# A change to a kernel

A Trainium2 kernel in raw Bass. Each change is traced through the code before it is run; then its result is given, and at the end why.

## The inputs

From the reference program:

~~~python
kernel_name = 'mk_adaln_d1_jaxref_r8_941446'
_drawn_inputs = setup_inputs
def setup_inputs(seed: int=0):
    np.random.seed(seed)
    _w = jnp.asarray
    def _L0_attn_setup():
        import jax, jax.numpy as jnp
        import numpy as np
        B, S, D, DV = (1, 512, 128, 128)
        key = jax.random.key(seed)
        kq, kk, kv, ks, kp = jax.random.split(key, 5)
        return {'q': jax.random.normal(kq, (B, S, D), dtype=jnp.float32), 'k': jax.random.normal(kk, (B, S, D), dtype=jnp.float32), 'v': jax.random.normal(kv, (B, S, DV), dtype=jnp.float32), 'scale_factor': jax.random.normal(ks, (1,), dtype=jnp.float32), 'dropout_p': jax.random.uniform(kp, (1,), dtype=jnp.float32)}
    _L0_attn_in = _L0_attn_setup()
    def _L0_ffn_setup():
        import jax, jax.numpy as jnp
        import numpy as np
        from jax import lax
        D = 128
        H = 512
        E = 8
        TOPK = 2
        key = jax.random.key(seed)
        ks = jax.random.split(key, 7)
        s = 0.02
        return {'x': jax.random.normal(ks[0], (2, 256, D), dtype=jnp.float32), 'W1': jax.random.normal(ks[1], (E, D, H), dtype=jnp.float32) * s, 'b1': jnp.zeros((E, H), dtype=jnp.float32), 'W2': jax.random.normal(ks[2], (E, H, D), dtype=jnp.float32) * s, 'b2': jnp.zeros((E, D), dtype=jnp.float32), 'Wr': jax.random.normal(ks[3], (D, E), dtype=jnp.float32) * s, 'br': jnp.zeros((E,), dtype=jnp.float32)}
    _L0_ffn_in = _L0_ffn_setup()
    _L0_c = _w((lambda *s: np.random.randn(*s).astype(np.float32) * 0.05)(4, 128))
    _L0_wmod = _w((lambda *s: np.random.randn(*s).astype(np.float32) * 0.05)(128, 6 * 128) * 128 ** (-0.5))
    _d = {'L0_attn_q': _L0_attn_in['q'], 'L0_attn_k': _L0_attn_in['k'], 'L0_attn_v': _L0_attn_in['v'], 'L0_attn_scale_factor': _L0_attn_in['scale_factor'], 'L0_attn_dropout_p': _L0_attn_in['dropout_p'], 'L0_ffn_W1': _L0_ffn_in['W1'], 'L0_ffn_b1': _L0_ffn_in['b1'], 'L0_ffn_W2': _L0_ffn_in['W2'], 'L0_ffn_b2': _L0_ffn_in['b2'], 'L0_ffn_Wr': _L0_ffn_in['Wr'], 'L0_ffn_br': _L0_ffn_in['br'], 'L0_c': _L0_c, 'L0_wmod': _L0_wmod}
    _x0 = _d['L0_attn_q']
    _d['L0_attn_q'] = jax.random.normal(jax.random.fold_in(jax.random.key(seed), 1), (4, 1024, 128), dtype=_x0.dtype)
    del _x0
    return _d
def setup_inputs(seed=0):
    import zlib
    import numpy as np
    out = dict(_drawn_inputs(seed))
    spreads = {'L0_ffn_b1': (0.0, 0.8), 'L0_ffn_b2': (0.0, 0.5), 'L0_ffn_br': (0.0, 0.47)}
    factors = {'L0_ffn_W1': 6.13, 'L0_ffn_W2': 5.546, 'L0_ffn_Wr': 3.745}
    for name, (base, spread) in spreads.items():
        noise = np.random.default_rng([zlib.crc32(name.encode()), seed]).standard_normal(out[name].shape)
        drawn = base * np.exp(spread * noise) if base else spread * noise
        out[name] = jnp.asarray(drawn.astype(out[name].dtype))
    for name, factor in factors.items():
        out[name] = (out[name] * factor).astype(out[name].dtype)
    return out
~~~

## The kernel

This version passes the check below.

~~~python
from contextlib import ExitStack
import concourse.bass as bass
from concourse import mybir
ALU = mybir.AluOpType
ACT = mybir.ActivationFunctionType
F32 = mybir.dt.float32
F32R = mybir.dt.float32r
AX_X = mybir.AxisListType.X
P = 128
TG = 4
GT = TG * P
SPLIT = 2
def adaln_block(nc, q, k, v, W1, b1, W2, b2, Wr, br, c, wmod, out):
    B, S, D = q.shape
    T = k.shape[1]
    E, _, H = W1.shape
    MODS = wmod.shape[1] // D
    KC = T // P
    HC = H // P
    NT = B * S // P
    NG = NT // TG
    GB = NG // B
    STEP = S // 4
    EPS = 1e-5
    R = E * HC + E + B
    HB = HC // 2
    EW = 2
    NW = 2 * (E // EW)
    GS = 4
    SA, CA, GA, SB, CB, GBM = range(6)
    assert D == P and T == GT and GB == 2 and MODS == 6 and KC == 4 and H == GT and E == 8
    with ExitStack() as ctx:
        def sb(name, shape, dt=F32):
            return ctx.enter_context(nc.sbuf_tensor(name, shape, dt))
        def sem(name):
            return ctx.enter_context(nc.semaphore(name))
        x_sb = sb("x_sb", [P, NT, D])
        w1hi = sb("w1hi", [P, E, H], F32R)
        w1lo = sb("w1lo", [P, E, H], F32R)
        w2hi = sb("w2hi", [P, E, HC * D], F32R)
        w2lo = sb("w2lo", [P, E, HC * D], F32R)
        h2hi = sb("h2hi", [P, 2 * GT], F32R)
        h2lo = sb("h2lo", [P, 2 * GT], F32R)
        wraw = sb("wraw", [P, 2, EW, H])
        gel = sb("gel", [P, 2, HC, GT])
        sphi = sb("sphi", [P, 2, HC, GT], F32R)
        splo = sb("splo", [P, 2, HC, GT], F32R)
        wm_sb = gel[:, 0, 0:2, :].rearrange("p a b -> p (a b)")[:, 0:MODS * D]
        ks = gel[:, 1, :, :].rearrange("p b (n d) -> p b n d", d=D)
        kT = sb("kT", [P, B * T])
        k_sb = sb("k_sb", [P, KC, D])
        v_sb = sb("v_sb", [P, KC * D])
        vg = sb("vg", [P, B * KC * D])
        pt = sb("pt", [P, KC, GT])
        probs = sb("probs", [P, 2, T])
        xh = sb("xh", [P, 2, TG, D])
        ht = sb("ht", [P, GT])
        h2 = sb("h2", [P, GT])
        acc = sb("acc", [P, GT])
        msk = sb("msk", [P, 2, GT])
        outT = sb("outT", [P, GT])
        gbc = sb("gbc", [P, GS, GT])
        gT = sb("gT", [E, GT])
        ident = sb("ident", [P, P])
        rows = outT[0:R, 0:P]
        ga_raw, ga_abs, ga_sign = acc, msk[:, 0, :], msk[:, 1, :]
        cols = sb("cols", [P, R])
        sil = sb("sil", [P, 3, B])
        mod = sb("mod", [P, MODS, B])
        gsgn = sb("gsgn", [P, 2, B])
        mod_g = sb("mod_g", [P, MODS, NG])
        xk = sb("xk", [B * KC, D])
        xkh = sb("xkh", [B * KC, D])
        kst = sb("kst", [B * KC, 6])
        kmv = sb("kmv", [B * KC, 4])
        kfac = sb("kfac", [P, B, KC])
        wr_sb = sb("wr_sb", [P, E])
        br_sb = sb("br_sb", [P, E])
        st = sb("st", [P, 2, TG, 6])
        mv = sb("mv", [P, 2, TG, 2])
        veps = sb("veps", [P, 2, TG])
        rstd = sb("rstd", [P, 2, TG])
        mhalf = sb("mhalf", [P, TG])
        warm = sb("warm", [P, 2])
        nmax = sb("nmax", [P, TG])
        rsum = sb("rsum", [P, TG])
        rinv = sb("rinv", [P, TG])
        lg = sb("lg", [P, TG, E])
        top = sb("top", [P, TG, 8])
        dlt = sb("dlt", [P, TG, E])
        keep = sb("keep", [P, TG, E])
        ex = sb("ex", [P, TG, E])
        em = sb("em", [P, TG, E])
        esum = sb("esum", [P, TG])
        einv = sb("einv", [P, TG])
        wgt = sb("wgt", [P, TG, E])
        b1c = cols[:, 0:E * HC]
        b2c = cols[:, E * HC:E * HC + E]
        cc = cols[:, E * HC + E:R]
        ps = [ctx.enter_context(nc.psum_tensor(f"ps{i}", [P, GT], F32)) for i in range(8)]
        ps_u, ps_o, ps_s, ps_x = ps[0:4], ps[4], ps[5:7], ps[7]
        ps_k, ps_rows, ps_kfac, ps_mod, ps_ga = ps[0:4], ps[4], ps[5], ps[6], ps[4]
        def first(g):
            return isinstance(g, int) and g == 0
        def scores_bank(n, t):
            return (ps_s[0], ps_s[1], ps_o, ps_u[0])[t] if isinstance(n, int) and n < 2 else ps_s[t % 2]
        def sums_bank(n):
            return ps_u[1] if first(n) else ps_x
        ONE = 1
        rows_in, xk_in, wm_in, k_in, v_in, router_in = map(sem, (
            "rows_in", "xk_in", "wm_in", "k_in", "v_in", "router_in"))
        x_in = [sem(f"x_in{i}") for i in range(B)]
        w_in = [sem(f"w_in{i}") for i in range(NW)]
        names = """zeroed ident_ready rows_T cols_ready cexp c1 crec sil_ready mod_ps mod_copied
            mod_ready mod_step modg_ready k_stat k_aggr k_var k_rstd xkh_ready kfac_ps kfac_ready ks_ready
            ks_ps kT_ready ga_ps ga_copied ga_step vg_ready w_hi w1_split w2_split""".split()
        names += """stat1 aggr1 var1 rstd1 xhat1 ht_ps ht_ready scores_ready nmax_ready exp_done pt_ps pt_ready
            pv_done x2_done rinv_ready stat2 aggr2 var2 rstd2 xhat2 h2_ps h2_ready h2_split
            log_ps lg_ready top_ready dlt_ready keep_ready ex_ready em_ready esum_ready einv_ready
            wgt_ready gT_ps gT_ready""".split()
        s = {n: sem(n) for n in names}
        names = "u_ready gel_ready sp_hi sp_ready o_ready gated added outT_done fin_ps y_done out_done".split()
        m = {n: sem("moe_" + n) for n in names}
        gbc_in = [sem(f"gbc_in{i}") for i in range(GS)]
        x_dram = q.rearrange("b s d -> (b s) d").rearrange("(n p) d -> p n d", p=P)
        xk_dram = q.rearrange("b (j r) d -> (b j) r d", r=STEP)[:, 0, :]
        out_dram = out.rearrange("b s d -> (b s) d").rearrange("(n p) d -> p n d", p=P)
        k_dram = k[0].rearrange("(n p) d -> p n d", p=P)
        v_dram = v[0].rearrange("(n p) d -> p n d", p=P)
        w1_dram = W1.rearrange("e d h -> d e h")
        w2_dram = W2.rearrange("e (c p) d -> p e c d", p=P)
        def piece(w1, w2, i):
            return (w1, w2)[i % 2][:, EW * (i // 2):EW * (i // 2 + 1), :]
        raw = [wraw[:, 0, :, :], wraw[:, 1, :, :], gbc[:, 0:EW, :], gbc[:, EW:GS, :], msk[:, :, :],
               wraw[:, 0, :, :], wraw[:, 1, :, :], wraw[:, 0, :, :]]
        RAW_WAIT = {4: (s["ga_step"], 4),
                    5: (s["w1_split"], 1), 6: (s["w2_split"], 1), 7: (s["w2_split"], 3)}
        def wait_all(eng, loaded, value, *counted):
            counted = [(of, n if isinstance(n, int) else eng.to_reg(n)) for of, n in counted]
            eng.wait_ge(loaded, value)
            for of, n in counted:
                eng.wait_ge(of, n)
        def slot_cols(t, g):
            if isinstance(g, int):
                return t[:, (g % 2) * GT:(g % 2 + 1) * GT]
            return t[:, bass.ts(g % 2, GT)]
        def batch_cols(t, g, width):
            b = g // GB if isinstance(g, int) else g >> (GB - 1)
            return t[:, b * width:(b + 1) * width] if isinstance(g, int) else t[:, bass.ts(b, width)]
        def group_tiles(g):
            return slice(g * TG, (g + 1) * TG) if isinstance(g, int) else bass.ts(g, TG)
        def col_of(mo, g):
            return mod_g[:, mo, g:g + 1] if isinstance(g, int) else mod_g[:, mo, bass.ds(g, 1)]
        def rounds(eng, do):
            do(0, before=False, att=True, inp=True, soft=False)
            with eng.Fori(1, NG - 2) as g:
                do(g, before=True, att=True, inp=True)
            do(NG - 2, before=True, att=True, inp=False)
            do(NG - 1, before=True, att=False, inp=False)
        with nc.Block() as block:
            @block.sync
            def _(sp):
                sp.dma_start(rows[0:E * HC, :], b1.rearrange("e (c p) -> (e c) p", p=P)).then_inc(rows_in, 16)
                sp.dma_start(rows[E * HC:E * HC + E, :], b2).then_inc(rows_in, 16)
                sp.dma_start(rows[E * HC + E:R, :], c).then_inc(rows_in, 16)
                def load_x(i):
                    t = slice(NT // B * i, NT // B * (i + 1))
                    sp.dma_start(x_sb[:, t, :], x_dram[:, t, :]).then_inc(x_in[i], 16)
                def load_w(i):
                    if i in RAW_WAIT:
                        sp.wait_ge(*RAW_WAIT[i])
                    e0 = EW * (i // 2)
                    dst = raw[i]
                    if i % 2 == 0:
                        sp.dma_start(dst, w1_dram[:, e0:e0 + EW, :]).then_inc(w_in[i], 16)
                    else:
                        for j in range(EW):
                            sp.dma_start(dst[:, j, :].rearrange("p (c d) -> p c d", c=HC),
                                         w2_dram[:, e0 + j, :, :]).then_inc(w_in[i], 16)
                load_x(0)
                for i in range(4):
                    load_w(i)
                load_x(1)
                for i in range(4, NW - 1):
                    load_w(i)
                for i in range(2, B):
                    load_x(i)
                def broadcast(g, e):
                    if e == 0:
                        sp.wait_ge(s["gT_ready"], g + 1)
                    if first(g) and e < GS:
                        sp.wait_ge(s["w1_split" if e < EW else "w2_split"], 2)
                    else:
                        sp.wait_ge(m["gated"], E * g + e - GS + 1)
                    sp.dma_start(gbc[:, e % GS, :], gT[e:e + 1, :].unsqueeze(1).to_broadcast([1, P, GT])).then_inc(gbc_in[e % GS], 16)
                def store(g):
                    sp.wait_ge(m["y_done"], g + 1)
                    sp.dma_start(out_dram[:, group_tiles(g), :], x_sb[:, group_tiles(g), :]).then_inc(m["out_done"], 16)
                def round_(g, before, att, inp, soft=True):
                    soft = soft and att
                    for e in range(E):
                        broadcast(g, e)
                        if first(g) and e == GS - 1:
                            load_w(NW - 1)
                    if before:
                        store(g - 1)
                rounds(sp, round_)
                store(NG - 1)
                sp.wait_ge(m["out_done"], 16 * NG)
            @block.gpsimd
            def _(pool):
                pool.memset(mhalf[:, :], -0.5).then_inc(s["zeroed"], 1)
                pool.memset(ident[:, :], 0.0).then_inc(s["zeroed"], 1)
                pool.wait_ge(s["zeroed"], 2)
                pool.affine_select(out=ident[:, :], in_=ident[:, :], compare_op=ALU.not_equal, fill=1.0,
                                   base=0, pattern=[[-1, P]], channel_multiplier=1).then_inc(s["ident_ready"], 1)
                pool.wait_ge(s["k_var"], 1)
                pool.tensor_tensor(kmv[:, 3:4], kmv[:, 2:3], mhalf[0:B * KC, 0:1], ALU.pow).then_inc(s["k_rstd"], 1)
                def root(which, n):
                    pool.wait_ge(s[f"var{which}"], n + 1)
                    pool.tensor_tensor(rstd[:, which - 1, :], veps[:, which - 1, :], mhalf[:, :],
                                       ALU.pow).then_inc(s[f"rstd{which}"], 1)
                def split_w1(i):
                    pool.wait_ge(s["w_hi"], 2 * i + 1)
                    pool.tensor_tensor(piece(w1lo, w2lo, 2 * i), raw[2 * i], piece(w1hi, w2hi, 2 * i).bitcast(F32),
                                       ALU.subtract).then_inc(s["w1_split"], 1)
                def split_input(n):
                    pool.wait_ge(s["h2_ready"], n + 1)
                    pool.tensor_tensor(slot_cols(h2lo, n), h2[:, :], slot_cols(h2hi, n).bitcast(F32),
                                       ALU.subtract).then_inc(s["h2_split"], 1)
                def add(g, e):
                    pool.wait_ge(m["gated"], E * g + e + 1)
                    if e > 1:
                        pool.wait_ge(m["added"], (E - 1) * g + e - 1)
                    pool.tensor_tensor(acc[:, :], acc[:, :], msk[:, e % 2, :], ALU.add).then_inc(m["added"], 1)
                def scale_out(g):
                    wait_all(pool, s["modg_ready"], 1, (m["added"], (E - 1) * (g + 1)), (m["fin_ps"], ONE + g))
                    pool.tensor_tensor(outT[:, :], acc[:, :], col_of(GBM, g).to_broadcast([P, GT]), ALU.mult).then_inc(m["outT_done"], 1)
                root(1, 0)
                pool.wait_ge(v_in, 16)
                pool.wait_ge(s["ga_step"], 4)
                for b in range(B):
                    pool.tensor_tensor(vg[:, b * KC * D:(b + 1) * KC * D].rearrange("p (n d) -> p n d", d=D),
                                       v_sb[:, :].rearrange("p (n d) -> p n d", d=D),
                                       ga_raw[:, b * D:(b + 1) * D].unsqueeze(1).to_broadcast([P, KC, D]),
                                       ALU.mult).then_inc(s["vg_ready"], 1)
                root(1, 1)
                split_w1(0)
                root(2, 0)
                split_input(0)
                for i in range(1, NW // 2):
                    split_w1(i)
                def round_(g, before, att, inp, soft=True):
                    soft = soft and att
                    for e in range(E):
                        if e == 2 and inp:
                            root(1, g + 2)
                        if e == 3 and att:
                            root(2, g + 1)
                        if e == 5 and att:
                            split_input(g + 1)
                        if e > 0:
                            add(g, e)
                    scale_out(g)
                rounds(pool, round_)
            @block.tensor
            def _(pe):
                pe.sem_inc(m["fin_ps"], ONE)
                pe.wait_ge(s["ident_ready"], 1)
                pe.wait_ge(rows_in, 48)
                pe.transpose(ps_rows[:, 0:R], rows, ident[0:R, 0:R]).then_inc(s["rows_T"], 1)
                pe.wait_ge(s["xkh_ready"], 1)
                pe.transpose(ps_kfac[:, 0:B * KC], xkh[:, :], ident[0:B * KC, 0:B * KC]).then_inc(s["kfac_ps"], 1)
                pe.wait_ge(s["sil_ready"], 1)
                pe.wait_ge(wm_in, 16)
                for mo in range(MODS):
                    mm = pe.matmul(ps_mod[:, mo * B:(mo + 1) * B], wm_sb[:, mo * D:(mo + 1) * D], sil[:, 2, :],
                                   start=True, stop=True)
                mm.then_inc(s["mod_ps"], 1)
                for b in range(B):
                    mm = pe.matmul(ps_ga[:, b * D:(b + 1) * D], sil[:, 2, b:b + 1].to_broadcast([P, P]),
                                   wm_sb[:, GA * D:(GA + 1) * D], start=True, stop=True)
                mm.then_inc(s["ga_ps"], 1)
                def turn(to, of):
                    for t in range(TG):
                        mm = pe.transpose(to[:, t * P:(t + 1) * P], of[:, t, :], ident[:, :])
                    return mm
                def turn_keys(b):
                    pe.wait_ge(s["ks_ready"], b + 1)
                    turn(ps_k[b], ks[:, b, :, :]).then_inc(s["ks_ps"], 1)
                def turn_input(n):
                    pe.wait_ge(s["xhat1"], n + 1)
                    if isinstance(n, int) and n == 1:
                        pe.wait_ge(s["pt_ready"], TG)
                    elif not first(n):
                        pe.wait_ge(s["lg_ready"], n)
                    turn(ps_x, xh[:, 0, :, :]).then_inc(s["ht_ps"], 1)
                def scores(n, t):
                    if t == 0:
                        pe.wait_ge(s["ht_ready"], n + 1)
                    if t >= 2 and not (isinstance(n, int) and n < 2):
                        pe.wait_ge(s["exp_done"], TG * n + t - 1)
                    pe.matmul(scores_bank(n, t)[:, :], ht[:, t * P:(t + 1) * P], batch_cols(kT, n, T),
                              start=True, stop=True).then_inc(s["scores_ready"], 1)
                def turn_probs(n, t):
                    pe.wait_ge(s["exp_done"], TG * n + t + 1)
                    if isinstance(n, int) and n == 1 and t < 3:
                        pe.wait_ge(*((s["ht_ready"], 2), (s["h2_ready"], 1), (s["lg_ready"], 1))[t])
                    elif t > 0:
                        pe.wait_ge(s["pt_ready"], TG * n + t)
                    elif not first(n):
                        pe.wait_ge(s["gT_ready"], n)
                    turn(ps_x, probs[:, t % 2, :].rearrange("p (c n) -> p c n", c=KC)).then_inc(s["pt_ps"], 1)
                def sums(n, tiles=range(TG)):
                    pe.wait_ge(s["pt_ready"], TG * n + tiles[-1] + 1)
                    if isinstance(n, int) and n == 1:
                        pe.wait_ge(s["gT_ready"], 1)
                    for t in tiles:
                        for j in range(KC):
                            mm = pe.matmul(sums_bank(n)[:, t * P:(t + 1) * P], pt[:, j, t * P:(t + 1) * P],
                                           batch_cols(vg, n, KC * D)[:, j * D:(j + 1) * D], start=(j == 0), stop=(j == KC - 1))
                    if tiles[-1] == TG - 1:
                        mm.then_inc(s["pv_done"], 1)
                def turn_input2(n, result):
                    pe.wait_ge(s["xhat2"], n + 1)
                    if first(n):
                        pe.wait_ge(s["pt_ready"], TG + 1)
                    if result:
                        pe.wait_ge(m["y_done"], n - 1)
                    turn(ps_x, xh[:, 1, :, :]).then_inc(s["h2_ps"], 1)
                def logits(n):
                    pe.wait_ge(s["h2_ready"], n + 1)
                    if first(n):
                        pe.wait_ge(s["pt_ready"], TG + 2)
                    for t in range(TG):
                        mm = pe.matmul(ps_x[:, t * E:(t + 1) * E], h2[:, t * P:(t + 1) * P], wr_sb[:, :],
                                       start=True, stop=True)
                    mm.then_inc(s["log_ps"], 1)
                def turn_gates(n, inp):
                    pe.wait_ge(s["wgt_ready"], n + 1)
                    if first(n):
                        pe.wait_ge(s["pt_ready"], 2 * TG)
                    else:
                        pe.wait_ge(*(s["ht_ready"], n + 2) if inp else (s["lg_ready"], n + 1))
                    for t in range(TG):
                        mm = pe.transpose(ps_x[0:E, t * P:(t + 1) * P], wgt[:, t, :], ident[:, :])
                    mm.then_inc(s["gT_ps"], 1)
                def turn_out(g, free, count):
                    pe.wait_ge(m["outT_done"], g + 1)
                    pe.wait_ge(free, count)
                    for t in range(TG):
                        mm = pe.transpose(ps_x[:, t * P:(t + 1) * P], outT[:, t * P:(t + 1) * P], ident[:, :])
                    mm.then_inc(m["fin_ps"], 1)
                def up(g, e):
                    if first(g) and e % EW == 0:
                        pe.wait_ge(s["w1_split"], e // EW + 1)
                    if e == 0:
                        pe.wait_ge(s["h2_split"], g + 1)
                    for j in range(HC):
                        if not (first(g) and e == 0):
                            pe.wait_ge(m["gel_ready"], HC * (E * g + e - 1) + j + 1)
                        w = slice(j * P, (j + 1) * P)
                        pe.matmul(ps_u[j][:, :], w1lo[:, e, w], slot_cols(h2hi, g), start=True, stop=False)
                        pe.matmul(ps_u[j][:, :], w1hi[:, e, w], slot_cols(h2lo, g), start=False, stop=False)
                        pe.matmul(ps_u[j][:, :], w1hi[:, e, w], slot_cols(h2hi, g), start=False, stop=True).then_inc(m["u_ready"], 1)
                def down(g, e):
                    i = E * g + e
                    if first(g) and e % EW == 0:
                        pe.wait_ge(s["w2_split"], e // EW + 1)
                    if not (first(g) and e == 0):
                        pe.wait_ge(m["gated"], i)
                    for j in range(HC):
                        if j % HB == 0:
                            pe.wait_ge(m["sp_ready"], 2 * i + j // HB + 1)
                        w, at = slice(j * P, (j + 1) * P), e % 2
                        pe.matmul(ps_o[:, :], w2lo[:, e, w], sphi[:, at, j, :], start=(j == 0), stop=False)
                        pe.matmul(ps_o[:, :], w2hi[:, e, w], splo[:, at, j, :], start=False, stop=False)
                        mm = pe.matmul(ps_o[:, :], w2hi[:, e, w], sphi[:, at, j, :], start=False, stop=(j == HC - 1))
                    mm.then_inc(m["o_ready"], 1)
                turn_input(0)
                turn_keys(0)
                pe.wait_ge(s["kT_ready"], 1)
                pe.wait_ge(s["ga_copied"], 1)
                for tile in range(TG):
                    scores(0, tile)
                turn_probs(0, 0)
                turn_keys(1)
                turn_probs(0, 1)
                turn_keys(2)
                turn_probs(0, 2)
                turn_keys(3)
                pe.wait_ge(s["kT_ready"], 2)
                pe.wait_ge(s["vg_ready"], B)
                sums(0, range(0, 2))
                turn_probs(0, 3)
                sums(0, range(2, 3))
                sums(0, range(3, 4))
                turn_input(1)
                for tile in range(TG):
                    scores(1, tile)
                turn_probs(1, 0)
                turn_input2(0, False)
                turn_probs(1, 1)
                pe.wait_ge(router_in, 32)
                logits(0)
                turn_probs(1, 2)
                turn_probs(1, 3)
                pe.wait_ge(s["kT_ready"], B)
                up(0, 0)
                def round_(g, before, att, inp, soft=True):
                    soft = soft and att
                    n = g + 1
                    for e in range(E):
                        if e == 0:
                            turn_gates(g, att)
                        if soft:
                            if e == 0:
                                scores(n, 0)
                                scores(n, 1)
                            if e == 1:
                                turn_probs(n, 0)
                                scores(n, 2)
                            if e == 2:
                                turn_probs(n, 2)
                        if att:
                            if e == 3:
                                sums(n)
                            if e == 5:
                                turn_input2(n, before)
                            if e == 7 and inp:
                                turn_input(n + 1)
                        if e == 4 and before:
                            turn_out(g - 1, *((s["x2_done"], n + 1) if att else (s["gT_ready"], NG)))
                        if e < E - 1:
                            up(g, e + 1)
                        elif att:
                            up(n, 0)
                        if soft:
                            if e == 1:
                                turn_probs(n, 1)
                                scores(n, 3)
                            if e == 2:
                                turn_probs(n, 3)
                        if att and e == 5:
                            logits(n)
                        down(g, e)
                rounds(pe, round_)
                turn_out(NG - 1, m["y_done"], NG - 1)
            @block.scalar
            def _(act):
                act.dma_start(xk[:, :], xk_dram).then_inc(xk_in, 16)
                act.dma_start(wm_sb, wmod).then_inc(wm_in, 16)
                def table(func, at):
                    act.activation(warm[:, at:at + 1], mhalf[:, 0:1], func)
                act.wait_ge(s["zeroed"], 1)
                table(ACT.Exp, 0)
                act.dma_start(k_sb[:, :, :], k_dram).then_inc(k_in, 16)
                act.dma_start(v_sb[:, :].rearrange("p (n d) -> p n d", d=D), v_dram).then_inc(v_in, 16)
                act.dma_start(wr_sb[:, :], Wr).then_inc(router_in, 16)
                act.dma_start(br_sb[:, :], br.rearrange("(a e) -> a e", a=1).broadcast_to([P, E])).then_inc(router_in, 16)
                act.wait_ge(s["cols_ready"], 1)
                act.activation(sil[:, 0, :], cc, ACT.Exp, scale=-1.0).then_inc(s["cexp"], 1)
                def input_T(n):
                    wait_all(act, s["modg_ready"], 1, (s["ht_ps"], n + 1), *([] if first(n) else [(s["scores_ready"], TG * n)]))
                    act.activation(ht[:, :], ps_x[:, :], ACT.Identity, bias=col_of(SA, n),
                                   scale=col_of(CA, n)).then_inc(s["ht_ready"], 1)
                def exps(n, t):
                    if t == 0 and not first(n):
                        act.wait_ge(s["rinv_ready"], n)
                    act.wait_ge(s["nmax_ready"], TG * n + t + 1)
                    act.activation(probs[:, t % 2, :], scores_bank(n, t)[:, :], ACT.Exp, bias=nmax[:, t:t + 1],
                                   accum_out=rsum[:, t:t + 1]).then_inc(s["exp_done"], 1)
                def probs_T(n, t):
                    act.wait_ge(s["pt_ps"], TG * n + t + 1)
                    act.activation(pt[:, :, t * P:(t + 1) * P], ps_x[:, :].rearrange("p (c n) -> p c n", c=KC),
                                   ACT.Copy).then_inc(s["pt_ready"], 1)
                def input2_T(n):
                    wait_all(act, s["modg_ready"], 1, (s["h2_ps"], n + 1), *([] if first(n) else [(s["h2_split"], n)]))
                    act.activation(h2[:, :], ps_x[:, :], ACT.Identity, bias=col_of(SB, n), scale=col_of(CB, n))
                    act.activation(slot_cols(h2hi, n), ps_x[:, :], ACT.Identity, bias=col_of(SB, n),
                                   scale=col_of(CB, n)).then_inc(s["h2_ready"], 1)
                def gate_exp(n):
                    act.wait_ge(s["dlt_ready"], n + 1)
                    if not first(n):
                        act.wait_ge(s["em_ready"], n)
                    act.activation(ex[:, :, :], dlt[:, :, :], ACT.Exp).then_inc(s["ex_ready"], 1)
                def gates_T(n):
                    act.wait_ge(s["gT_ps"], n + 1)
                    if not first(n):
                        for i in range(GS):
                            act.wait_ge(gbc_in[i], 16 * (E // GS) * n)
                    act.activation(gT[:, :], ps_x[0:E, :], ACT.Copy).then_inc(s["gT_ready"], 1)
                def hi_w(i):
                    act.wait_ge(w_in[i], 16 if i % 2 == 0 else 16 * EW)
                    act.activation(piece(w1hi, w2hi, i), raw[i],
                                   ACT.Copy).then_inc(s["w_hi"], 1)
                def keys_T(b):
                    act.wait_ge(s["ks_ps"], b + 1)
                    act.activation(kT[:, b * T:(b + 1) * T], ps_k[b][:, :], ACT.Copy).then_inc(s["kT_ready"], 1)
                def gelus(g, e):
                    i = E * g + e
                    for j in range(HC):
                        act.wait_ge(m["u_ready"], HC * i + j + 1)
                        if j % HB == 0 and not (first(g) and e < 2):
                            act.wait_ge(m["sp_ready"], 2 * (i - 2) + j // HB + 1)
                        n = e * HC + j
                        act.activation(gel[:, e % 2, j, :], ps_u[j][:, :], ACT.Gelu,
                                       bias=b1c[:, n:n + 1]).then_inc(m["gel_ready"], 1)
                input_T(0)
                act.wait_ge(s["ga_ps"], 1)
                act.activation(ga_raw[:, :], ps_ga[:, :], ACT.Copy).then_inc(s["ga_copied"], 1)
                keys_T(0)
                exps(0, 0)
                exps(0, 1)
                for tile in range(TG):
                    probs_T(0, tile)
                    if tile < 2:
                        exps(0, tile + 2)
                    if tile < B - 1:
                        keys_T(tile + 1)
                input_T(1)
                hi_w(0)
                exps(1, 0)
                hi_w(1)
                exps(1, 1)
                probs_T(1, 0)
                input2_T(0)
                exps(1, 2)
                probs_T(1, 1)
                exps(1, 3)
                gate_exp(0)
                probs_T(1, 2)
                probs_T(1, 3)
                table(ACT.Gelu, 1)
                hi_w(2)
                hi_w(3)
                gelus(0, 0)
                hi_w(4)
                def round_(g, before, att, inp, soft=True):
                    soft = soft and att
                    n = g + 1
                    for e in range(E):
                        if e == 0:
                            gates_T(g)
                        if soft:
                            if e == 1:
                                probs_T(n, 0)
                            if e == 2:
                                probs_T(n, 2)
                        if att:
                            if e == 5:
                                input2_T(n)
                            if e == 7 and inp:
                                input_T(n + 1)
                        if e < E - 1:
                            gelus(g, e + 1)
                        elif att:
                            gelus(n, 0)
                        if soft:
                            if e == 0:
                                table(ACT.Exp, 0)
                                exps(n, 0)
                                exps(n, 1)
                                table(ACT.Gelu, 1)
                            if e == 1:
                                probs_T(n, 1)
                                table(ACT.Exp, 0)
                                exps(n, 2)
                                exps(n, 3)
                                table(ACT.Gelu, 1)
                            if e == 2:
                                probs_T(n, 3)
                        if att and e == 6:
                            table(ACT.Exp, 0)
                            gate_exp(n)
                            table(ACT.Gelu, 1)
                        if first(g) and e < 3:
                            hi_w(5 + e)
                rounds(act, round_)
            @block.vector
            def _(dve):
                dve.wait_ge(s["rows_T"], 1)
                dve.tensor_copy(cols[:, :], ps_rows[:, 0:R]).then_inc(s["cols_ready"], 1)
                dve.wait_ge(xk_in, 16)
                dve.bn_stats(kst[:, :], xk[:, :]).then_inc(s["k_stat"], 1)
                dve.wait_ge(s["k_stat"], 1)
                dve.bn_aggr(kmv[:, 0:2], kst[:, :]).then_inc(s["k_aggr"], 1)
                dve.wait_ge(s["k_aggr"], 1)
                dve.tensor_scalar(kmv[:, 2:3], kmv[:, 1:2], EPS, None, ALU.add).then_inc(s["k_var"], 1)
                dve.wait_ge(s["cexp"], 1)
                dve.tensor_scalar(sil[:, 1, :], sil[:, 0, :], 1.0, None, ALU.add).then_inc(s["c1"], 1)
                dve.wait_ge(s["c1"], 1)
                dve.reciprocal(sil[:, 0, :], sil[:, 1, :]).then_inc(s["crec"], 1)
                dve.wait_ge(s["crec"], 1)
                dve.wait_ge(s["cols_ready"], 1)
                dve.tensor_tensor(sil[:, 2, :], cc, sil[:, 0, :], ALU.mult).then_inc(s["sil_ready"], 1)
                dve.wait_ge(s["k_rstd"], 1)
                dve.tensor_scalar(xkh[:, :], xk[:, :], kmv[:, 0:1], kmv[:, 3:4], ALU.subtract, ALU.mult).then_inc(s["xkh_ready"], 1)
                def modulation():
                    dve.wait_ge(s["mod_ps"], 1)
                    dve.tensor_copy(mod[:, :, :], ps_mod[:, 0:MODS * B].rearrange("p (m b) -> p m b", b=B)).then_inc(s["mod_copied"], 1)
                    dve.wait_ge(s["mod_copied"], 1)
                    dve.tensor_scalar(mod[:, CA, :], mod[:, CA, :], 1.0, None, ALU.add)
                    dve.tensor_scalar(mod[:, CB, :], mod[:, CB, :], 1.0, None, ALU.add)
                    dve.tensor_scalar(gsgn[:, 0, :], mod[:, GBM, :], 0.0, 2.0, ALU.is_ge, ALU.mult).then_inc(s["mod_step"], 1)
                    dve.scalar_tensor_tensor(out=gsgn[:, 1, :], in0=mod[:, GBM, :], scalar=-1.0, in1=mod[:, GBM, :],
                                             op0=ALU.mult, op1=ALU.max).then_inc(s["mod_step"], 1)
                    dve.wait_ge(s["mod_step"], 2)
                    dve.tensor_scalar(gsgn[:, 0, :], gsgn[:, 0, :], -1.0, None, ALU.add).then_inc(s["mod_step"], 1)
                    dve.tensor_scalar(gsgn[:, 1, :], gsgn[:, 1, :], 0.25, None, ALU.max).then_inc(s["mod_step"], 1)
                    dve.wait_ge(s["mod_step"], 4)
                    dve.tensor_tensor(mod[:, GBM, :], gsgn[:, 0, :], gsgn[:, 1, :], ALU.mult).then_inc(s["mod_ready"], 1)
                def modulation_of_groups():
                    dve.wait_ge(s["mod_ready"], 1)
                    for g in range(GB):
                        op = dve.tensor_copy(mod_g[:, :, :].rearrange("p m (b g) -> p m b g", g=GB)[:, :, :, g], mod[:, :, :])
                    op.then_inc(s["modg_ready"], 1)
                def key_factors():
                    dve.wait_ge(s["kfac_ps"], 1)
                    dve.wait_ge(s["mod_ready"], 1)
                    for b in range(B):
                        dve.tensor_scalar(kfac[:, b, :], ps_kfac[:, b * KC:(b + 1) * KC], mod[:, CA, b:b + 1],
                                          mod[:, SA, b:b + 1], ALU.mult, ALU.add).then_inc(s["kfac_ready"], 1)
                def scale_keys(b):
                    dve.wait_ge(k_in, 16)
                    dve.wait_ge(s["kfac_ready"], B)
                    for j in range(KC):
                        op = dve.tensor_scalar(ks[:, b, j, :], k_sb[:, j, :], kfac[:, b, j:j + 1], None, ALU.mult)
                    op.then_inc(s["ks_ready"], 1)
                def ga_rows():
                    dve.wait_ge(s["ga_copied"], 1)
                    dve.tensor_scalar(ga_sign, ga_raw[:, :], 0.0, 2.0, ALU.is_ge, ALU.mult).then_inc(s["ga_step"], 1)
                    dve.scalar_tensor_tensor(out=ga_abs, in0=ga_raw[:, :], scalar=-1.0, in1=ga_raw[:, :],
                                             op0=ALU.mult, op1=ALU.max).then_inc(s["ga_step"], 1)
                    dve.wait_ge(s["ga_step"], 2)
                    dve.tensor_scalar(ga_abs, ga_abs, 0.25, None, ALU.max).then_inc(s["ga_step"], 1)
                    dve.wait_ge(s["ga_step"], 3)
                    dve.scalar_tensor_tensor(out=ga_raw[:, :], in0=ga_sign, scalar=-1.0, in1=ga_abs,
                                             op0=ALU.add, op1=ALU.mult).then_inc(s["ga_step"], 1)
                def tile_of(n, t):
                    if isinstance(n, int):
                        return x_sb[:, TG * n + t, :]
                    return x_sb[:, bass.ds(TG * n + t, 1), :].rearrange("p a d -> p (a d)")
                def stats(which, n):
                    i = which - 1
                    before = [] if first(n) else [(s[f"aggr{which}"], TG * n)]
                    if which == 2:
                        before.append((s["x2_done"], n + 1))
                    wait_all(dve, x_in[0], 16, *before)
                    for t in range(TG):
                        dve.bn_stats(st[:, i, t, :], tile_of(n, t)).then_inc(s[f"stat{which}"], 1)
                    wait_all(dve, x_in[0], 16, (s[f"stat{which}"], TG * n + TG),
                             *([] if first(n) else [(s[f"xhat{which}"], n)]))
                    for t in range(TG):
                        dve.bn_aggr(mv[:, i, t, :], st[:, i, t, :]).then_inc(s[f"aggr{which}"], 1)
                    dve.wait_ge(s[f"aggr{which}"], TG * n + TG)
                    dve.tensor_scalar(veps[:, i, :], mv[:, i, :, 1], EPS, None, ALU.add).then_inc(s[f"var{which}"], 1)
                def normalize(which, n):
                    i = which - 1
                    dve.wait_ge(s[f"rstd{which}"], n + 1)
                    if not first(n):
                        dve.wait_ge(s[("ht_ps", "h2_ps")[i]], n)
                    for t in range(TG):
                        op = dve.tensor_scalar(xh[:, i, t, :], tile_of(n, t), mv[:, i, t, 0:1], rstd[:, i, t:t + 1],
                                               ALU.subtract, ALU.mult)
                    op.then_inc(s[f"xhat{which}"], 1)
                def maxima(n, t):
                    dve.wait_ge(s["scores_ready"], TG * n + t + 1)
                    dve.tensor_reduce(nmax[:, t:t + 1], scores_bank(n, t)[:, :], AX_X, ALU.max,
                                      negate=True).then_inc(s["nmax_ready"], 1)
                def denominators(n):
                    dve.wait_ge(s["exp_done"], TG * (n + 1))
                    if not first(n):
                        dve.wait_ge(s["x2_done"], n)
                    dve.reciprocal(rinv[:, :], rsum[:, :]).then_inc(s["rinv_ready"], 1)
                def residual(n):
                    dve.wait_ge(s["pv_done"], n + 1)
                    dve.wait_ge(s["rinv_ready"], n + 1)
                    for t in range(TG):
                        xt = tile_of(n, t)
                        op = dve.scalar_tensor_tensor(out=xt, in0=sums_bank(n)[:, t * P:(t + 1) * P], scalar=rinv[:, t:t + 1],
                                                      in1=xt, op0=ALU.mult, op1=ALU.add)
                    op.then_inc(s["x2_done"], 1)
                def gate_logits(n):
                    dve.wait_ge(s["log_ps"], n + 1)
                    dve.wait_ge(router_in, 32)
                    dve.tensor_tensor(lg[:, :, :], ps_x[:, 0:TG * E].rearrange("p (t e) -> p t e", e=E),
                                      br_sb[:, :].unsqueeze(1).to_broadcast([P, TG, E]), ALU.add).then_inc(s["lg_ready"], 1)
                    wait_all(dve, router_in, 32, (s["lg_ready"], n + 1))
                    for t in range(TG):
                        op = dve.max(top[:, t, :], lg[:, t, :])
                    op.then_inc(s["top_ready"], 1)
                    dve.wait_ge(s["top_ready"], n + 1)
                    dve.tensor_tensor(dlt[:, :, :], lg[:, :, :], top[:, :, 0:1].to_broadcast([P, TG, E]),
                                      ALU.subtract).then_inc(s["dlt_ready"], 1)
                    dve.tensor_tensor(keep[:, :, :], lg[:, :, :], top[:, :, 1:2].to_broadcast([P, TG, E]),
                                      ALU.is_ge).then_inc(s["keep_ready"], 1)
                def gate_weights(n):
                    dve.wait_ge(s["ex_ready"], n + 1)
                    dve.wait_ge(s["keep_ready"], n + 1)
                    dve.tensor_tensor(em[:, :, :], ex[:, :, :], keep[:, :, :], ALU.mult).then_inc(s["em_ready"], 1)
                    dve.wait_ge(s["em_ready"], n + 1)
                    dve.tensor_reduce(esum[:, :], em[:, :, :], AX_X, ALU.add).then_inc(s["esum_ready"], 1)
                    dve.wait_ge(s["esum_ready"], n + 1)
                    dve.reciprocal(einv[:, :], esum[:, :]).then_inc(s["einv_ready"], 1)
                    dve.wait_ge(s["einv_ready"], n + 1)
                    if not first(n):
                        dve.wait_ge(s["gT_ps"], n)
                    dve.tensor_tensor(wgt[:, :, :], em[:, :, :], einv[:, :].unsqueeze(2).to_broadcast([P, TG, E]),
                                      ALU.mult).then_inc(s["wgt_ready"], 1)
                def split(g, e, half):
                    i = E * g + e
                    c = slice(half * HB, (half + 1) * HB)
                    dve.wait_ge(m["gel_ready"], HC * i + (half + 1) * HB)
                    dve.tensor_copy(sphi[:, e % 2, c, :], gel[:, e % 2, c, :]).then_inc(m["sp_hi"], 1)
                    dve.wait_ge(m["sp_hi"], 2 * i + half + 1)
                    dve.tensor_tensor(splo[:, e % 2, c, :], gel[:, e % 2, c, :], sphi[:, e % 2, c, :].bitcast(F32),
                                      ALU.subtract).then_inc(m["sp_ready"], 1)
                def gate(g, e):
                    i = E * g + e
                    dve.wait_ge(m["o_ready"], i + 1)
                    dve.wait_ge(gbc_in[e % GS], 16 * ((E // GS) * g + e // GS + 1))
                    if e == 0:
                        if not first(g):
                            dve.wait_ge(m["outT_done"], g)
                    elif not (first(g) and e <= 2):
                        dve.wait_ge(m["added"], (E - 1) * g + max(e - 2, 0))
                    dve.scalar_tensor_tensor(out=acc[:, :] if e == 0 else msk[:, e % 2, :], in0=ps_o[:, :],
                                             scalar=b2c[:, e:e + 1], in1=gbc[:, e % GS, :],
                                             op0=ALU.add, op1=ALU.mult).then_inc(m["gated"], 1)
                def finish(g):
                    dve.wait_ge(m["fin_ps"], ONE + g + 1)
                    at = group_tiles(g)
                    dve.tensor_tensor(x_sb[:, at, :], ps_x[:, :].rearrange("p (t d) -> p t d", d=D), x_sb[:, at, :],
                                      ALU.add).then_inc(m["y_done"], 1)
                def split_w2(i):
                    dve.wait_ge(s["w_hi"], 2 * i + 2)
                    dve.tensor_tensor(piece(w1lo, w2lo, 2 * i + 1), raw[2 * i + 1], piece(w1hi, w2hi, 2 * i + 1).bitcast(F32),
                                      ALU.subtract).then_inc(s["w2_split"], 1)
                dve.wait_ge(x_in[0], 16)
                stats(1, 0)
                normalize(1, 0)
                modulation()
                modulation_of_groups()
                key_factors()
                scale_keys(0)
                ga_rows()
                scale_keys(1)
                maxima(0, 0)
                scale_keys(2)
                maxima(0, 1)
                maxima(0, 2)
                scale_keys(3)
                maxima(0, 3)
                stats(1, 1)
                denominators(0)
                normalize(1, 1)
                residual(0)
                stats(2, 0)
                maxima(1, 0)
                split_w2(0)
                normalize(2, 0)
                maxima(1, 1)
                maxima(1, 2)
                maxima(1, 3)
                gate_logits(0)
                gate_weights(0)
                denominators(1)
                split_w2(1)
                split(0, 0, 0)
                split(0, 0, 1)
                for i in range(1, B):
                    dve.wait_ge(x_in[i], 16)
                def round_(g, before, att, inp, soft=True):
                    soft = soft and att
                    n = g + 1
                    for e in range(E):
                        ge, nexte = (g, e + 1) if e < E - 1 else (n, 0)
                        if soft:
                            if e == 0:
                                maxima(n, 0)
                                maxima(n, 1)
                            if e == 1:
                                maxima(n, 2)
                            if e == 2:
                                denominators(n)
                        if att:
                            if e == 2 and inp:
                                stats(1, n + 1)
                            if e == 3:
                                residual(n)
                        if e == 4 and before:
                            finish(g - 1)
                        if att and e == 4:
                            normalize(2, n)
                        if e < E - 1 or att:
                            split(ge, nexte, 0)
                        if soft and e == 1:
                            maxima(n, 3)
                        if att:
                            if e == 5:
                                gate_logits(n)
                            if e == 6 and inp:
                                normalize(1, n + 1)
                            if e == 7:
                                gate_weights(n)
                        if e < E - 1 or att:
                            split(ge, nexte, 1)
                        if first(g) and e in (0, 2):
                            split_w2(2 + e // 2)
                        if first(g) and e == 0:
                            dve.wait_ge(s["w1_split"], 3)
                        gate(g, e)
                        if att and e == 3:
                            stats(2, n)
                rounds(dve, round_)
                finish(NG - 1)
_INS = ['L0_attn_q', 'L0_attn_k', 'L0_attn_v', 'L0_ffn_W1', 'L0_ffn_b1', 'L0_ffn_W2', 'L0_ffn_b2',
        'L0_ffn_Wr', 'L0_ffn_br', 'L0_c', 'L0_wmod']
def kernel(**inputs):
    import numpy as _np
    import concourse.bacc as _bacc
    from concourse import mybir as _mybir
    from concourse.bass_utils import run_bass_kernel_spmd as _run
    nc = _bacc.Bacc("TRN2", target_bir_lowering=False, num_devices=1)
    arrays, args = {}, []
    for name in _INS:
        a = _np.ascontiguousarray(inputs[name])
        arrays[f"in_{name}_dram"] = a
        args.append(nc.dram_tensor(f"in_{name}_dram", a.shape, _mybir.dt.from_np(a.dtype), kind="ExternalInput").ap())
    out = nc.dram_tensor("out_0_dram", inputs['L0_attn_q'].shape, _mybir.dt.float32, kind="ExternalOutput").ap()
    adaln_block(nc, *args, out)
    r = _run(nc, [arrays], core_ids=[0])
    return r.results[0]["out_0_dram"]
~~~

## The check

Each version is built for the chip and then run in the instruction-level simulator with its race detector on. The run must end, and the outputs must be finite and agree with the reference within bounds. A version can fail by a data race, a semaphore race, a deadlock, NaN or inf, wrong values, a read of memory that it has not written, or a refusal by the build. The simulator fills memory that was never written with NaN and refuses most reads of bytes that still belong to an earlier tile.

## Change 1, to the kernel above

~~~diff
--- before.py
+++ after.py
@@ -99,13 +99,13 @@
         cc = cols[:, E * HC + E:R]
         ps = [ctx.enter_context(nc.psum_tensor(f"ps{i}", [P, GT], F32)) for i in range(8)]
         ps_u, ps_o, ps_s, ps_x = ps[0:4], ps[4], ps[5:7], ps[7]
-        ps_k, ps_rows, ps_kfac, ps_mod, ps_ga = ps[0:4], ps[4], ps[5], ps[6], ps[4]
+        ps_k, ps_rows, ps_kfac, ps_mod, ps_ga = (ps[0], ps[1], ps[2], ps[1]), ps[4], ps[5], ps[6], ps[4]
         def first(g):
             return isinstance(g, int) and g == 0
         def scores_bank(n, t):
             return (ps_s[0], ps_s[1], ps_o, ps_u[0])[t] if isinstance(n, int) and n < 2 else ps_s[t % 2]
         def sums_bank(n):
-            return ps_u[1] if first(n) else ps_x
+            return ps_u[3] if first(n) else ps_x
         ONE = 1
         rows_in, xk_in, wm_in, k_in, v_in, router_in = map(sem, (
             "rows_in", "xk_in", "wm_in", "k_in", "v_in", "router_in"))
@@ -246,9 +246,10 @@
                                        ALU.mult).then_inc(s["vg_ready"], 1)
                 root(1, 1)
                 split_w1(0)
+                split_w1(1)
                 root(2, 0)
                 split_input(0)
-                for i in range(1, NW // 2):
+                for i in range(2, NW // 2):
                     split_w1(i)
                 def round_(g, before, att, inp, soft=True):
                     soft = soft and att
@@ -287,6 +288,8 @@
                     return mm
                 def turn_keys(b):
                     pe.wait_ge(s["ks_ready"], b + 1)
+                    if b == 3:
+                        pe.wait_ge(s["kT_ready"], 2)
                     turn(ps_k[b], ks[:, b, :, :]).then_inc(s["ks_ps"], 1)
                 def turn_input(n):
                     pe.wait_ge(s["xhat1"], n + 1)
@@ -386,12 +389,12 @@
                 turn_probs(0, 0)
                 turn_keys(1)
                 turn_probs(0, 1)
+                pe.wait_ge(s["vg_ready"], 1)
+                sums(0, range(0, 1))
                 turn_keys(2)
                 turn_probs(0, 2)
+                sums(0, range(1, 2))
                 turn_keys(3)
-                pe.wait_ge(s["kT_ready"], 2)
-                pe.wait_ge(s["vg_ready"], B)
-                sums(0, range(0, 2))
                 turn_probs(0, 3)
                 sums(0, range(2, 3))
                 sums(0, range(3, 4))
@@ -403,10 +406,11 @@
                 turn_probs(1, 1)
                 pe.wait_ge(router_in, 32)
                 logits(0)
+                up(0, 0)
                 turn_probs(1, 2)
                 turn_probs(1, 3)
                 pe.wait_ge(s["kT_ready"], B)
-                up(0, 0)
+                pe.wait_ge(s["vg_ready"], B)
                 def round_(g, before, att, inp, soft=True):
                     soft = soft and att
                     n = g + 1
@@ -512,16 +516,21 @@
                 keys_T(0)
                 exps(0, 0)
                 exps(0, 1)
-                for tile in range(TG):
-                    probs_T(0, tile)
-                    if tile < 2:
-                        exps(0, tile + 2)
-                    if tile < B - 1:
-                        keys_T(tile + 1)
+                probs_T(0, 0)
+                exps(0, 2)
+                keys_T(1)
+                probs_T(0, 1)
+                exps(0, 3)
+                keys_T(2)
+                probs_T(0, 2)
+                keys_T(3)
+                hi_w(0)
+                probs_T(0, 3)
+                hi_w(1)
                 input_T(1)
-                hi_w(0)
+                hi_w(2)
+                hi_w(3)
                 exps(1, 0)
-                hi_w(1)
                 exps(1, 1)
                 probs_T(1, 0)
                 input2_T(0)
@@ -529,11 +538,9 @@
                 probs_T(1, 1)
                 exps(1, 3)
                 gate_exp(0)
+                table(ACT.Gelu, 1)
                 probs_T(1, 2)
                 probs_T(1, 3)
-                table(ACT.Gelu, 1)
-                hi_w(2)
-                hi_w(3)
                 gelus(0, 0)
                 hi_w(4)
                 def round_(g, before, att, inp, soft=True):
@@ -758,11 +765,11 @@
                 residual(0)
                 stats(2, 0)
                 maxima(1, 0)
-                split_w2(0)
+                maxima(1, 1)
                 normalize(2, 0)
-                maxima(1, 1)
                 maxima(1, 2)
                 maxima(1, 3)
+                split_w2(0)
                 gate_logits(0)
                 gate_weights(0)
                 denominators(1)
~~~

### Trace

1. Hunks in order.
- `ps_k` becomes banks ps[0], ps[1], ps[2], ps[1]; `sums_bank(0)` moves from ps[1] to ps[3].
- Pool: `split_w1(1)` moves before `root(2, 0)` (w_hi, w1_split, w1lo).
- `turn_keys(3)` gains `wait_ge(kT_ready, 2)`.
- PE: `sums(0, ...)` is split per tile, and the first one waits for vg_ready 1.
- PE: `up(0, 0)` (ps[0..3], u_ready) moves before `turn_probs(1, 2)`, `turn_probs(1, 3)` and the kT_ready wait; the vg_ready B wait moves to the end.
- ACT: the prologue is unrolled, and `hi_w(0..3)` come before `exps(1, 0)`. The Gelu table load moves before `probs_T(1, 2)`.
- DVE: `maxima(1, 1)` goes before `normalize(2, 0)`, and `split_w2(0)` goes after `maxima(1, 3)`.

2. Key banks. `turn_keys(1)` and `turn_keys(3)` share ps[1]. Can the second overwrite data that `keys_T(1)` still reads? `keys_T(1)` raises kT_ready to 2, and the new wait asks for 2, so that closes it. Bank ps[0]: `scores(0, 3)` writes it after `kT_ready` 1, which `keys_T(0)` raises. `turn_keys(2)` uses ps[2], which has no earlier user.

3. Sums in ps[3]. Tile 0 waits for pt_ready 1 and vg_ready 1. Pool raises vg_ready to 1 after writing batch 0's columns, and `batch_cols(vg, 0, ...)` reads exactly those. No `ps_k` entry names ps[3] any more. Tiles use disjoint columns, each chain begins with start and ends before the next chain begins, so a cleared bit harms no finished sum. `residual(0)` reads `sums_bank(0)` = ps[3] after pv_done 1. The later vg batches are covered by the `vg_ready` B wait before the rounds, and `sums(1)` runs only inside a round.

4. Could the order of waits be a cycle? ACT `hi_w(0..3)` waits for w_in[0..3], and SP issues those loads without `RAW_WAIT`. Pool `split_w1(1)` needs w_hi 3, given by `hi_w(2)`, before `exps(1, 0)`. Then `root(2, 0)` needs var2 from `stats(2, 0)`, which needs pv_done through `residual(0)`. PE reaches pv_done after pt_ready 4, and ACT gives that in `probs_T(0, 3)`, behind only `hi_w(0)`. `turn_keys(3)` needs kT_ready 2, given by `keys_T(1)`, which precedes `probs_T(0, 1)` on ACT. PE `turn_probs(0, 1)` needs exp_done 2 and pt_ready 1, both raised earlier. DVE `scale_keys(3)` sits after `maxima(0, 2)`, whose scores are issued before. No cycle appears here.

5. `up(0, 0)` before `turn_probs(1, 2)`: does it wait for something behind it? It asks for w1_split 1 and h2_split 1. Pool gives the latter after `h2_ready` 1 from `input2_T(0)`, which needs h2_ps from `turn_input2(0, False)`, earlier on PE. This finishes without `turn_probs(1, 2)`. No hang.

6. Who else holds ps[0..3] at the new place? For ps[1], `keys_T(3)` reads it, and the kT_ready B wait now follows `up(0, 0)`. ACT runs `keys_T(3)` before `probs_T(0, 3)`, and PE has already waited for pt_ready 4 and more; the Trainium skill's engine notes call ScalarE strict FIFO, and the increments follow the reads, so that access is behind. For ps[2], `keys_T(2)` is earlier still. For ps[3], `residual(0)` precedes `stats(2, 0)` and `normalize(2, 0)`; stats waits for `x2_done` 1, and `turn_input2` waits for xhat2 1. Closed.

7. For ps[0]: `scores_bank(1, 3)` returns `ps_u[0]`. `scores(1, 3)` writes ps[0]. Two readers follow: `maxima(1, 3)` on DVE and `exps(1, 3)` on ACT, which raises exp_done to 8. Is either ordered before `pe.matmul(ps_u[0][:, :], w1lo[:, 0, w], ...)`?
Waits PE meets after `scores(1, 3)`:
- `turn_probs(1, 0)`: exp_done 5, ht_ready 2.
- `turn_input2(0)`: xhat2 1, pt_ready 5.
- `turn_probs(1, 1)`: exp_done 6, h2_ready 1.
- `logits(0)`: router_in 32, h2_ready 1, pt_ready 6.
- `up(0, 0)`: w1_split 1, h2_split 1. For g = 0, e = 0 the gel_ready wait is skipped.
ACT order: `exps(1, 0)`, `exps(1, 1)`, `probs_T(1, 0)`, `input2_T(0)`, `exps(1, 2)`, `probs_T(1, 1)` (pt_ready 6), `exps(1, 3)`. The strongest ACT fact PE holds is pt_ready 6, and `exps(1, 3)` comes after it.

8. Could Pool carry the order? Before `split_input(0)` Pool waits for w_hi 3, var2 1 and h2_ready 1. ACT raised w_hi 3 before `exps(1, 0)`, and h2_ready 1 comes before `exps(1, 2)`. Could DVE? xhat2 1 comes from `normalize(2, 0)`, and `maxima(1, 2)` and `maxima(1, 3)` follow it. Neither path reaches nmax_ready 8 or exp_done 8. Before the change, `turn_probs(1, 3)` stood in front and waited for `exp_done` 8, which implies both readers. That wait is now behind the write.

9. So the first matmul of `up(0, 0)` with start=True may overwrite tile 3's scores of group 1 while DVE or ACT reads them. PE can pass after pt_ready 6 while `exps(1, 3)` has just begun. The bank is also the same bank in the same quadrants; the Trainium skill's PSUM page calls a TensorE write with a ScalarE or VectorE access there a `PSUM_COLLISION`, with no arbitration.

10. Remaining places. `turn_probs(1, 2)` on ps_x still waits for lg_ready 1, after `logits(0)` was read. `split_w2(0)` is later, but `load_w(6)` waits for w2_split 1, and `hi_w(4)` needs only w_in[4]. SP loads x after w 4..6, and DVE waits on x_in[1] in the prologue, after split_w2(0). `stats(1, 1)` reads tiles 4..7, inside x_in[0]'s eight. The Gelu table load before Copy evacuations writes only `warm`. `gelus(0, 0)` writes gel[:, 0], whose wm_sb readers ended long before.

11. Weighing: the bank reuse for keys and sums is covered. The unordered pair, `up(0, 0)` writing ps[0] against `exps(1, 3)` and `maxima(1, 3)` reading it, is missing its order on every schedule, though the overlap in time may vary. Wrong values could follow from it, but the race detector should meet the pair first. The forecast is a data race.

Verdict before the run: it fails with a data race (chance of passing: 4 in 100).

### Result

The version failed with a data race.

~~~text
PsumBankConflict: PSUM bank conflict (core 0): PE WRITE(ps0) and the earlier Activation READ(ps0) both use PSUM bank 0, partitions 0-31, and nothing orders them: the earlier instruction is Activation instruction #35 and engine PE is only synchronized with Activation instructions through #34.
Prior Instruction I-2036 : ACT Activation wait:S[nmax_ready]>=8 out=[dt.float32@probs_set+512:[[1024, 128], [1, 512]], dt.float32@rsum_set+3:[[4, 128], [1, 1]]] in=[dt.float32@ps0_set:[[512, 128], [1, 512]], dt.float32@nmax_set+3:[[4, 128], [1, 1]], 1, 0] func=ActivationFunctionType.Exp  update:S[exp_done]++1
Current Instruction I-531 :  PE Matmult wait:S[h2_split]>=1 out=[dt.float32@ps0_set:[[512, 128], [1, 512]]] in=[dt.float32r@h2hi_set:[[1024, 128], [1, 512]], dt.float32r@w1lo_set:[[4096, 128], [1, 128]]] start_tensor_calc=True stop_tensor_calc=False tile_size=(128, 128) tile_position=(0, 0) 
~~~

## Trying a fix

Step 7 found it: Activation #35, reading ps0 after nmax_ready 8, is `exps(1, 3)`; the PE write waiting for h2_split 1 opens `up(0, 0)`, and PE knows ACT only through #34. Waiting there for exp_done 8 orders both readers and keeps the early `up(0, 0)`.

~~~diff
--- before.py
+++ after.py
@@ -407,4 +407,5 @@
                 pe.wait_ge(router_in, 32)
                 logits(0)
+                pe.wait_ge(s["exp_done"], 2 * TG)
                 up(0, 0)
                 turn_probs(1, 2)
~~~

Exp_done 8 is raised by `exps(1, 3)`, which itself waits for `maxima(1, 3)` through nmax_ready 8, so both readers of ps[0] precede the write. The new risk is a cycle: `exps(1, 3)` needs pt_ps 6 and all scores of group 1, issued earlier on PE, and nothing behind `up(0, 0)`. The moved key banks, sums and weight splits also look ordered. A fault hidden by the first one remains a small risk. Chance of passing: 93 in 100.

The patched version passed the check.

The pass confirms that the wait for `exp_done` 8 orders the pair, and that no second fault was behind it in the simulator; the patched version was not run on a chip. The patch cures the fault. It gives up only the start of the first `up(0, 0)` before `maxima(1, 3)` and `exps(1, 3)` are done; `exps(1, 2)` was already in front, since `logits(0)` waits for pt_ready 6 and ACT runs `exps(1, 2)` before `probs_T(1, 1)`. The early place stays. Keeping `up(0, 0)` off ps[0] would be another way, not tried. No hunk was tested alone.

## Why change 1 failed

Two engines on one PSUM bank and quadrant need an order between them; the rule comes from the message and from the Trainium skill's PSUM page. Before the change, `turn_probs(1, 3)` gave it by waiting for `exp_done` 4 + 3 + 1 = 8 ahead of `up(0, 0)`.

On a chip. That page reports an error and wrong data for overlapping accesses, and the matmul would also replace scores not yet read, so a chip could be harmed (not run).

The trace in hindsight. The forecast of a data race was right. Steps 7 and 8 decided it: they listed each wait PE holds after `scores(1, 3)`, found pt_ready 6 as the strongest ACT fact, and showed that Pool and DVE carry nothing later.

Step 10 has a false phrase, "SP loads x after w 4..6": `load_x(0)` precedes all the weights and `load_x(1)` precedes the loop over 4 to 6; only x 2 and 3 follow it. The verdict did not rest on this.

The patched version leaves the key banks, the sums in ps[3] and the reordered `hi_w` calls as the change set them, and the check accepts them together.

To carry over. When a matmul into a reused PSUM bank is hoisted over other PE work, list the waits inside the work it passes and check that each earlier access of that bank by another engine, read or write, is still covered, directly or through a chain, by a wait in front of the write.
